# A change to a kernel

A Trainium2 kernel in raw Bass. Each change is traced through the code before it is run; then its result is given, and at the end why.

## The inputs

From the reference program:

~~~python
kernel_name = 'mk_flamingo_gated_d2_seqx_r8_9b69f9'
~~~

The reference program's inputs, by name, type and shape:

~~~text
x: float32 [32, 64, 128]
ctx_1024: float32 [32, 64, 128]
g_xattn: float32 [2]
g_ffn: float32 [2]
L0_xattn_Wq: float32 [128, 128]
L0_xattn_bq: float32 [128]
L0_xattn_Wk: float32 [128, 128]
L0_xattn_bk: float32 [128]
L0_xattn_Wv: float32 [128, 128]
L0_xattn_bv: float32 [128]
L0_xattn_Wo: float32 [128, 128]
L0_xattn_bo: float32 [128]
L0_ffn_Wr: float32 [128, 8]
L0_ffn_W1: float32 [8, 128, 512]
L0_ffn_b1: float32 [8, 512]
L0_ffn_W2: float32 [8, 512, 128]
L0_ffn_b2: float32 [8, 128]
L1_xattn_Wq: float32 [128, 128]
L1_xattn_bq: float32 [128]
L1_xattn_Wk: float32 [128, 128]
L1_xattn_bk: float32 [128]
L1_xattn_Wv: float32 [128, 128]
L1_xattn_bv: float32 [128]
L1_xattn_Wo: float32 [128, 128]
L1_xattn_bo: float32 [128]
L1_ffn_w_gate: float32 [352, 128]
L1_ffn_w_up: float32 [352, 128]
L1_ffn_w_down: float32 [128, 352]
~~~

## The kernel

This version passes the check below. Parts that the changes do not touch are left out, as marked.

~~~python
from contextlib import ExitStack
import numpy as np
import concourse.bass as bass
from concourse import mybir
F32 = mybir.dt.float32
I32 = mybir.dt.int32
ALU = mybir.AluOpType
ACT = mybir.ActivationFunctionType
AX = mybir.AxisListType.X
P = 128
B, S, D = 32, 64, 128
TILES = B * S // P
H, HD = 16, 8
E, FF, TOPK = 8, 512, 2
FC = FF // P
MLP = 352
MT = 3
BLK = 16
FINE = 2.0 ** 22
EPS = 1e-5
G4 = TILES // 4
PAIRS = TILES // 2
WHOLE = PAIRS - 2
LAST = 2 * (PAIRS - WHOLE)
RPT = 2
MOE_TILES = (B * TOPK + E * (RPT - 1)) // RPT
SLOTS = RPT * MOE_TILES
NCOL = max(B, MOE_TILES)
NONE = B
WEXP = FF + FC * D + FC
DFT = 32
SPARE = RPT
ROWS = B + SPARE
RADIX = 64
FAR = 3.0e38
RPC = 4
CODES = SLOTS // RPC
CODE_MAX = RADIX ** RPC - 1
# ... lines 39 to 45 stand in the diff
    ("gate", 4), ("half", TILES), ("wq0", D), ("wq0r", D),
    ("wo0", 2 * D), ("bv_col", 32), ("wo_t", D), ("wr", E), ("iota_e", E), ("iota_s", SLOTS), ("spare", SLOTS), ("iota_j", MOE_TILES), ("before_b", B), ("ones", P),
    ("bcol", 1), ("before_e", E), ("upto_e", E), ("b2", D),
    ("dft", P), ("wq1", D), ("wk1", D), ("wv1", D), ("bias1", 3), ("heads", 15 * H), ("idft_p", P), ("idft_r", P),
    ("iota_t", S), ("dft_g", 2 * P), ("wo1", D), ("idft_o", P), ("bo1", D),
]
COL = {}
_n = 0
for _name, _w in _COLS:
    COL[_name] = (_n, _n + _w)
    _n += _w
NPAR = _n
NPAR_K, NPAR_A = COL["cos"][0], COL["wo0"][0]
class Steps:
    def __init__(self, eng, sem):
        self.eng, self.sem, self.base, self.n = eng, sem, 0, 0
    def at(self, base):
        self.base, self.n = base, 0
    def did(self, ins):
        ins.then_inc(self.sem, 1)
        self.n += 1
        return ins
    def mark(self, ins):
        self.did(ins)
        return self.base + self.n
    def after(self, count):
        self.eng.wait_ge(self.sem, count)
    def settle(self):
        self.eng.wait_ge(self.sem, self.base + self.n)
    def step(self, ins):
        self.did(ins)
        self.settle()
def build(nc, a):
    with ExitStack() as ctx:
# ... lines 80 to 90 left out
        ps = ctx.enter_context(nc.psum_tensor("ps", [P, 8, 512], F32))
# ... lines 92 to 103 left out
        def pc(name, parts=P):
            lo, hi = COL[name]
            return par[0:parts, lo:hi]
# ... lines 107 to 142 left out
        y1 = [carve(27904, 4, P), carve(25600, 4, P)]
        qv, qm, qd, xqT = ([carve(k + 512 * i, 4 * D) for i in range(2)] for k in range(14336, 18432, 1024))
        sg, hh, hq = ([carve(k + 2 * MLP * i, 2, MLP) for i in range(2)] for k in range(0, 12 * MLP, 4 * MLP))
        hm, hd = ([carve(k + 2 * MLP * i, 2 * MLP) for i in range(2)] for k in range(12 * MLP, 20 * MLP, 4 * MLP))
        hT = [carve(7040 + 2 * MT * P * i, 2, MT, P) for i in range(2)]
        stats, mv, ve, rstd = sm(TILES, 6), sm(TILES, 2), sm(TILES), sm(TILES)
        negmean, shift, spare = sm(TILES), sm(TILES), sm(1)
        tg, b64 = sm(4), sm(3, 8)
        mx = [sm(H) for _ in range(2)]
        pooled, lg, lmax, lidx, lidf = sm(B), sm(E), sm(8), sm(8).bitcast(mybir.dt.uint32), sm(2)
        ld, le, lw = sm(1), sm(1), sm(2)
        ls = sm(1)
        oh, mem, wt, wtT = sm(2, E), sm(E), sm(E), sm(B)
        tcol, tend, base2, rank = sm(NCOL), sm(MOE_TILES), sm(E), sm(E)
        slot_t, slot_k, ohs, ohb, ohw = sm(2, E), sm(2), sm(2, SLOTS), sm(SLOTS), sm(SLOTS)
        pk, pk1, packed, experts = sm(SLOTS), sm(CODES), sm(CODES).bitcast(I32), sm(MOE_TILES).bitcast(I32)
        v8, s4 = sm(2, 8), sm(2)
        bo1g = sm(D)
        wmx, wsc, win = sm(NB_W), sm(NB_W), sm(NB_W)
        xmx, xsc, xin = ([sm(4 * D // BLK) for _ in range(2)] for _ in range(3))
        NH = MLP // BLK
        hsc, hin = ([sm(2 * NH) for _ in range(3)] for _ in range(2))
        hmx = [sm(2 * NH, 2)[:, :, 0] for _ in range(3)]
        assert taken[0] <= 2136, taken[0]
        names = """ld_wk ld_par ld_x0 ld_x1 ld_ctx0 ld_ctx1 ld_ctx2 q_raw q_turned ld_rest ld_ctxn ld_wall ld_ffn kbd_first kbd_second kbd_done spare_zero vbd_zero vbd_half hmask_ready bias_rows bias_product bias_ready x_biased gates preloaded
        ve_ready pow_done rstd_ready xn_a xn_a_late dve_a proj rope_half rope_sum v_done v_used tr1 tr1_used
        s_done mx_done s_sub exp_done tp_done pt_done pv_done rl_done an_done at_done at_copied y_done x1_done
        xn_b xn_b_late tr2 tr2_used pool_sums pooled_ready route_mm route_in dve_r ld_ready le_ready experts_ready packed_ready weights_spread wt_ready wt_turned wt_copied b2_done acc_ready
        cf_done cf_used kv_done kv_used bias64_ready
        w0 w1 w2 w3 w4 w5 xg_done h_done hg_done y2_done acc_done
# ... lines 173 to 179 stand in the diff
        w_sem = [m[f"w{i}"] for i in range(6)]
        block = ctx.enter_context(nc.Block())
        scale = float(HD) ** -0.5
        ln = {"pool": 0, "tiles": 0}
        def ln_stats(dve, st, g0, g1):
            for t in range(g0, g1):
                st.did(dve.bn_stats(stats[:, t, :], x[:, t, :]))
            st.settle()
            for t in range(g0, g1):
                dve.bn_aggr(mv[:, t, :], stats[:, t, :]).then_inc(m["ve_ready"], 1)
        def normalise(eng, g0, g1, done, nth):
            eng.wait_ge(m["rstd_ready"], nth)
            for t in range(g0, g1):
                if eng is nc.scalar:
                    ins = eng.activation(xn[:, t, :], x[:, t, :], ACT.Identity, bias=shift[:, t:t + 1], scale=rstd[:, t:t + 1])
                else:
                    ins = eng.tensor_scalar(xn[:, t, :], x[:, t, :], rstd[:, t:t + 1], shift[:, t:t + 1], ALU.mult, ALU.add)
                ins.then_inc(done, 1)
        def powers(pool, g0, g1):
            ln["pool"] += 1
            ln["tiles"] += g1 - g0
            pool.wait_ge(m["ve_ready"], ln["tiles"])
            pool.tensor_scalar(ve[:, g0:g1], mv[:, g0:g1, 1], EPS, None, ALU.add).then_inc(m["pow_done"], 1)
            pool.tensor_scalar(negmean[:, g0:g1], mv[:, g0:g1, 0], -1.0, None, ALU.mult).then_inc(m["pow_done"], 1)
            pool.wait_ge(m["pow_done"], 3 * ln["pool"] - 2)
            pool.tensor_tensor(rstd[:, g0:g1], ve[:, g0:g1], pc("half")[:, g0:g1], ALU.pow).then_inc(m["pow_done"], 1)
            pool.wait_ge(m["pow_done"], 3 * ln["pool"])
            pool.tensor_tensor(shift[:, g0:g1], negmean[:, g0:g1], rstd[:, g0:g1], ALU.mult).then_inc(m["rstd_ready"], 1)
        def blocks(z):
            return z.rearrange("p (n k) -> p n k", k=BLK)
        def spread(z, nblk):
            return z.unsqueeze(2).broadcast_to([P, nblk, BLK])
        def fp4_scale(eng, st, src, nblk, amax, sc, inv, v):
            st.step(eng.tensor_reduce(amax, blocks(src), AX, ALU.max, apply_absolute_value=True))
            st.step(eng.tensor_scalar(sc, amax, FINE / 6.0, FINE * 1e-12, ALU.mult, ALU.max))
            st.step(eng.reciprocal(inv, sc))
            return fp4_shrunk(eng, blocks(v), blocks(src), spread(inv, nblk))
        def fp4_shrunk(eng, out, src, inv):
            return eng.scalar_tensor_tensor(out, src, 1.0 - 2.0 ** -24, inv, ALU.mult, ALU.mult)
# ... lines 219 to 223 left out
        def fp4_unscale(eng, diff, sc, nblk, out):
            return eng.tensor_tensor(blocks(out), blocks(diff), spread(sc, nblk), ALU.mult)
# ... lines 226 to 260 left out
        def _(pool):
# ... lines 262 to 268 left out
            def bias_rows():
                pool.wait_ge(m["ld_rest"], 16)
                pool.tensor_copy(bvrep, pc("bv_col")[:, H:H + 1].broadcast_to([P, P])).then_inc(m["bias_rows"], 1)
                pool.tensor_copy(borow, pc("ident")[:, H:H + 1].broadcast_to([P, P])).then_inc(m["bias_rows"], 1)
            def head_blocks(g):
# ... lines 274 to 276 left out
                for j in range(8):
                    pool.tensor_scalar(kbd[g % 2][:, j, :], cols, hmask[:, j:j + 1], None, ALU.mult).then_inc(m["kbd_done"], 1)
            pool.wait_ge(m["hmask_ready"], 2)
            for r in range(G4 + 2):
# ... lines 281 to 284 left out
                pool.tensor_tensor(dst, rt[r % 2][0], rt[r % 2][1], ALU.add).then_inc(m["rope_sum"], 1)
                if r == 3:
                    bias_rows()
            def bias_added(g):
                pool.wait_ge(m["xn_a_late" if g >= 2 else "xn_a"], 4 * (g % 2) + 4)
                pool.wait_ge(m["bias_ready"], 1)
                pool.tensor_tensor(x[:, 4 * g:4 * g + 4, :], x[:, 4 * g:4 * g + 4, :],
                                   bout.unsqueeze(1).broadcast_to([P, 4, D]), ALU.add).then_inc(m["x_biased"], 1)
            def late_queries(g):
                for j, table in enumerate(("cos", "sin")):
                    pool.wait_ge(m["q_raw"], 2 * (g - 2) + j + 1)
                    pool.tensor_tensor(qraw[g - 2][j], qraw[g - 2][j], pc(table).unsqueeze(1).broadcast_to([P, 8, S]),
                                       ALU.mult).then_inc(m["q_turned"], 1)
                pool.wait_ge(m["q_turned"], 2 * (g - 1))
                pool.tensor_tensor(qT[:, 8 * g:8 * g + 8, :], qraw[g - 2][0], qraw[g - 2][1], ALU.add).then_inc(m["rope_sum"], 1)
# ... lines 300 to 325 left out
            pool.tensor_tensor(blocks(wv), blocks(wnat), spread(win, NB_W), ALU.mult).then_inc(m["wv_ready"], 1)
            gather(6, 7)
            pool.wait_ge(m["wabs_ready"], 1)
            pool.tensor_tensor(blocks(wm), blocks(wm), spread(win, NB_W), ALU.mult).then_inc(m["wm_ready"], 1)
            gather(7, 8)
            pool.wait_ge(m["wm_ready"], 1)
            pool.tensor_scalar(wm, wm, FINE, 1.5, ALU.mult, ALU.max).then_inc(m["wm_ready"], 1)
# ... lines 333 to 346 left out
            def values_added(q):
                pool.wait_ge(m["of_done"], 2 * q + 2)
                pool.tensor_tensor(of1[:, 2 * q:2 * q + 2, :], of1[:, 2 * q:2 * q + 2, :], of2[:, 2 * q:2 * q + 2, :],
                                   ALU.add).then_inc(m["of_ready"], 1)
# ... lines 351 to 372 left out
        def _(act):
# ... lines 374 to 379 left out
            act.activation(tg, pc("gate"), ACT.Tanh).then_inc(m["gates"], 1)
            def values_kept(r):
                act.wait_ge(m["v_done"], r + 1)
                for half in range(2):
# ... lines 384 to 386 left out
                    act.copy(vbd[rows, 4 * r:4 * r + 4, :, lo:lo + HD], src).then_inc(m["v_used"], 1)
            def x_transposed(g):
                act.wait_ge(m["tr1"], g + 1)
                act.copy(xt[:, 512 * g:512 * g + 512], ps[:, 6 + g % 2, :]).then_inc(m["tr1_used"], 1)
# ... lines 391 to 397 left out
            def key_blocks(g, first, last):
# ... lines 399 to 401 left out
                for j in range(first, last):
                    act.activation(kbd[g][:, j, :], cols, ACT.Identity, scale=hmask[:, j:j + 1]).then_inc(m["kbd_second" if g else "kbd_first"], 1)
            def late_projection(g):
                act.wait_ge(m["proj"], G4 + g + 1)
                col = COL["bias0"][0]
                for j in range(2):
                    act.activation(qraw[g - 2][j].rearrange("p b s -> p (b s)"), ps[:, 2 * g + j, :], ACT.Identity,
# ... lines 409 to 417 left out
            def exponent(t):
                act.wait_ge(m["s_sub"], t + 1)
                act.activation(pr[t % 2], ssub[t % 2].rearrange("p h s -> p (h s)"), ACT.Exp, scale=scale).then_inc(m["exp_done"], 1)
            def probs_turned(t):
                for half in range(2):
                    act.wait_ge(m["tp_done"], 2 * t + (half + 1))
                    act.copy(pT[t % 2][:, 4 * half:4 * half + 4, :].rearrange("p a c -> p (a c)"),
                             ps[:, 4 + half, :]).then_inc(m["pt_done"], 1)
            def output_turned(t):
                act.wait_ge(m["at_done"], t + 1)
                act.copy(anT[t % 2], ps[:, 6 + t % 2, 2 * P:3 * P]).then_inc(m["at_copied"], 1)
            def context_turned(g):
                act.wait_ge(m["cf_done"], g + 1)
                act.copy(ctxF[:, 512 * g:512 * g + 512], ps[:, CTX_BANK[g], :]).then_inc(m["cf_used"], 1)
            def tokens_turned(g):
                act.wait_ge(m["tr2"], g + 1)
                act.copy(xt[:, 512 * g:512 * g + 512], ps[:, g, :]).then_inc(m["tr2_used"], 1)
            def kv_turned(n):
                act.wait_ge(m["kv_done"], n + 1)
                z = kf if n < G4 else vf
                act.copy(z[:, 8 * (n % G4):8 * (n % G4) + 8].rearrange("p b c s -> p (b c s)"), ps[:, KV_BANK[n], :]).then_inc(m["kv_used"], 1)
# ... lines 439 to 473 left out
                ins.then_inc(m["hg_done"], 1)
            for j in range(MOE_TILES):
                gelu(j)
                if j == 6:
                    act.wait_ge(m["ld_ffn"], 16)
                    act.activation(wm, wnat, ACT.Abs).then_inc(m["wabs_ready"], 1)
            preload(ACT.Exp)
            def weights_turned(g):
                act.wait_ge(m["wq_tr"], g + 1)
                dst = wdT.rearrange("p c d -> p (c d)") if g == 2 else wguT[:, MT * P * g:MT * P * (g + 1)]
                src = ps[:, 2 + g % 2, 0:MT * P]
                ins = act.activation(dst, src, ACT.Identity, scale=tg[:, 3:4]) if g == 2 else act.copy(dst, src)
                ins.then_inc(m["wq_used"], 1)
            def x_turned(g):
                act.wait_ge(m["xf_done"], g + 1)
                act.copy(xf[:, 512 * g:512 * g + 512], ps[:, 2 * (g % 2), :]).then_inc(m["xf_used"], 1)
            def sums_read(k):
                act.wait_ge(m["hs_done"], k + 1)
                act.copy(cfs[k].rearrange("p k c -> p (k c)"), ps[:, 4 + k, :]).then_inc(m["hs_read"], 1)
            def sums_turned(k):
                act.wait_ge(m["hs_turned"], k + 1)
                act.copy(cfT[k].rearrange("p n c -> p (n c)"), ps[:, 4 + k, 0:2 * P]).then_inc(m["cf_ready"], 1)
            def exp_lead(k):
                act.wait_ge(m["lead_ready"], k + 1)
                act.activation(ec, lead, ACT.Exp).then_inc(m["lead_exp"], 1)
            def turn_gx(k, part):
                act.wait_ge(m["lags_turned"], k + 1)
                act.copy(gx[k][:, part::2], ps[:, 4 + k, 0:P].rearrange("p (t h) -> p t h", h=H)[:, part::2].unsqueeze(3)
                         .broadcast_to([P, TILES // 4, H, HD])).then_inc(m["gx_ready"], 1)
            def y1_turned(g):
# ... lines 504 to 510 stand in the diff
            normalise(act, 0, 4, m["xn_c"], 7)
            x_turned(0)
            normalise(act, 4, 8, m["xn_c"], 8)
            kv_turned(5)
            x_turned(1)
            normalise(act, 8, 12, m["xn_c"], 9)
            normalise(act, 14, 16, m["xn_c"], 10)
            x_turned(2)
            x_turned(3)
            sums_read(0)
            sums_turned(0)
            sums_read(1)
            sums_turned(1)
            exp_lead(0)
            turn_gx(0, 0)
            exp_lead(1)
            turn_gx(0, 1)
            kv_turned(6)
            kv_turned(7)
            turn_gx(1, 0)
            turn_gx(1, 1)
            preload(ACT.Silu)
            y1_turned(0)
            y1_turned(1)
            def turned_x(g):
                act.wait_ge(m["xqt_done"], g + 1)
                if g >= 2:
                    act.wait_ge(m["gu_done"], 2 * (g - 1))
                act.copy(xqT[g % 2], ps[:, 0, :]).then_inc(m["xqt_used"], 1)
            def silu(q):
                act.wait_ge(m["gate_done"], q + 1)
                act.activation(sg[q % 2], ps[:, 1:3, 0:MLP], ACT.Silu).then_inc(m["sg_done"], 1)
            def magnitude(q):
                act.wait_ge(m["hv_done"], q + 1)
                if q >= 2:
                    act.wait_ge(m["hd_done"], q - 1)
                src = hh[q % 2].rearrange("p a n -> p (a n)")
                for cols in [slice(0, 2 * MLP)] if q < PAIRS - 1 else [slice(0, MLP), slice(MLP, 2 * MLP)]:
                    act.activation(hm[q % 2][:, cols], src[:, cols], ACT.Abs, scale=FINE).then_inc(m["hm_done"], 1)
            def x_magnitude(g):
                act.wait_ge(m["xv_done"], g + 1)
# ... lines 552 to 569 stand in the diff
                act.copy(x[:, 2 * q:2 * q + 2, :].rearrange("p t d -> p (t d)"), ps[:, 7, 0:2 * D]).then_inc(m["x4_done"], 1)
            def half_turned(n):
                p, t = WHOLE + n // 2, n % 2
                act.wait_ge(m["ht_done"], WHOLE + n + 1)
                act.copy(hT[p % 2][:, t].rearrange("p k b -> p (k b)"), ps[:, 5 + t, 0:MT * P]).then_inc(m["ht_used"], 1)
            def half_finish(n):
                act.wait_ge(m["dn_done"], WHOLE + n + 1)
                act.copy(x[:, 2 * WHOLE + n, :], ps[:, 1 + n, 0:D]).then_inc(m["x4_done"], 1)
            for q in range(PAIRS):
                if q + 1 < PAIRS:
                    silu(q + 1)
                if q >= 3:
                    finish(q - 3)
                if q in (0, 2, 4):
                    turned_x(q // 2 + 1)
                if q >= 2:
                    act.wait_ge(m["ht_done"], q - 1)
                    act.copy(hT[q % 2].rearrange("p a k b -> p a (k b)"), ps[:, 5:7, 0:MT * P]).then_inc(m["ht_used"], 1)
                magnitude(q)
                if q in (0, 2):
                    x_magnitude(q // 2 + 2)
            finish(WHOLE - 1)
            half_turned(0)
            half_turned(1)
            half_finish(0)
            half_turned(2)
            half_finish(1)
            half_turned(3)
            half_finish(2)
            half_finish(3)
        @block.vector
        def _(dve):
# ... lines 602 to 605 left out
            dve.tensor_reduce(hsum, pc("ident").rearrange("p (h d) -> p h d", d=HD), AX, ALU.add).then_inc(m["hmask_ready"], 1)
            dve.wait_ge(m["hmask_ready"], 1)
            dve.tensor_tensor(hmask, hsum[:, 0:8], hsum[:, 8:H], ALU.add).then_inc(m["hmask_ready"], 1)
            for r in range(G4 + 2):
                if r in (1, 2):
                    dve.wait_ge(x_sem[r - 1], 16)
                    ln_stats(dve, st, 8 * (r - 1), 8 * r)
# ... lines 613 to 616 left out
                for j, table in enumerate(("cos", "sin")):
                    dve.scalar_tensor_tensor(
                        rt[r % 2][j], ps[:, 2 * (r % 2) + j, :].rearrange("p (b s) -> p b s", s=S), par[:, col + j:col + j + 1],
                        pc(table).unsqueeze(1).broadcast_to([P, 8, S]), ALU.add, ALU.mult).then_inc(m["rope_half"], 1)
                if r == 2:
                    dve.wait_ge(m["rope_sum"], 1)
                    dve.wait_ge(m["hmask_ready"], 2)
                    for j in range(4):
                        dve.tensor_scalar(kbd[0][:, j, :], kT[:, 0:8, :].rearrange("p b s -> p (b s)"), hmask[:, j:j + 1], None,
                                          ALU.mult).then_inc(m["kbd_first"], 1)
# ... lines 627 to 646 left out
            def divide(t):
                dve.wait_ge(m["rl_done"], t + 1)
                dve.tensor_tensor(an[t % 2].rearrange("p (h d) -> p h d", d=HD), values_out(t % 2)[:, :, 0:HD],
                                  rl[t % 2].unsqueeze(2).broadcast_to([P, H, HD]), ALU.mult).then_inc(m["an_done"], 1)
            def add_out(t):
                dve.wait_ge(m["y_done"], t + 1)
                dve.wait_ge(m["x_biased"], t // 4 + 1)
                dve.scalar_tensor_tensor(x[:, t, :], ps[:, 6 + t % 2, 3 * P:4 * P], tg[:, 0:1], x[:, t, :],
                                         ALU.mult, ALU.add).then_inc(m["x1_done"], 1)
# ... lines 656 to 659 left out
            for t in range(TILES):
                if t + 2 < TILES:
                    row_max(t + 2)
                if t == 0:
                    dve.wait_ge(m["gates"], 1)
                    dve.wait_ge(m["bias_product"], 1)
                    dve.tensor_scalar(bout, ps[:, 7, 0:D], tg[:, 0:1], None, ALU.mult).then_inc(m["bias_ready"], 1)
# ... lines 667 to 672 left out
                if t in (9, 13, 15):
                    g0, g1 = {9: (0, 8), 13: (8, 12), 15: (12, 15)}[t]
                    dve.wait_ge(m["x1_done"], g1)
                    ln_stats(dve, st, g0, g1)
# ... lines 677 to 680 left out
            ln_stats(dve, st, TILES - 1, TILES)
            sr = Steps(dve, m["dve_r"])
            dve.tensor_scalar(b64, pc("bias1").unsqueeze(2).broadcast_to([P, 3, 8]), float(S), None, ALU.mult).then_inc(m["bias64_ready"], 1)
            def pool_group(g):
                dve.wait_ge(m["tr2_used"], g + 1)
                dve.tensor_reduce(pooled[:, 8 * g:8 * g + 8], xt[:, 512 * g:512 * g + 512].rearrange("p (b s) -> p b s", s=S),
                                  AX, ALU.add).then_inc(m["pooled_ready"], 1)
# ... lines 688 to 693 left out
            sr.step(dve.tensor_scalar(lg[0:B], ps[0:B, 1, 0:E], 1.0 / S, None, ALU.mult))
# ... lines 695 to 700 left out
            dve.tensor_tensor(mem[0:B], oh[0:B, 0, :], oh[0:B, 1, :], ALU.add).then_inc(m["route_in"], 1)
# ... lines 702 to 704 left out
            sr.step(dve.tensor_scalar(tcol[0:E], ps[0:E, 1, 0:NCOL], 1.0 / RPT, (RPT - 1) / (2.0 * RPT), ALU.mult, ALU.add))
            dve.tensor_scalar(tcol[0:E], tcol[0:E], 1.5 * 2 ** 23, 1.5 * 2 ** 23, ALU.add, ALU.subtract).then_inc(m["route_in"], 1)
            dve.wait_ge(m["le_ready"], 1)
            sr.step(dve.tensor_scalar(ls[0:B], le[0:B], 1.0, None, ALU.add))
# ... lines 709 to 711 left out
            sr.step(dve.scalar_tensor_tensor(base2[0:B], ps[0:B, 0, 0:E], float(RPT), rank[0:B], ALU.mult, ALU.add))
            for k in range(2):
                sr.did(dve.tensor_tensor(slot_t[0:B, k, :], oh[0:B, k, :], base2[0:B], ALU.mult))
            sr.settle()
            sr.step(dve.tensor_reduce(slot_k[0:B], slot_t[0:B], AX, ALU.add))
# ... lines 717 to 721 left out
            dve.tensor_tensor(ohb[0:B], ohs[0:B, 0, :], ohs[0:B, 1, :], ALU.add).then_inc(m["route_in"], 1)
            sr.step(dve.tensor_tensor(lw[0:B, 1:2], le[0:B], lw[0:B, 0:1], ALU.mult))
            dve.wait_ge(m["route_mm"], 5)
            sr.step(dve.scalar_tensor_tensor(pk[0:1], ps[0:1, 0, 0:SLOTS], 0.0, pc("spare", 1), ALU.is_equal, ALU.mult))
            sr.step(dve.scalar_tensor_tensor(pk[0:1], ps[0:1, 0, 0:SLOTS], float(NONE), pk[0:1], ALU.add, ALU.add))
            slot = pk[0:1].rearrange("p (j k) -> p j k", k=RPC)
            high = slot[:, :, RPC - 1]
            for k in reversed(range(RPC - 1)):
                sr.step(dve.scalar_tensor_tensor(pk1[0:1], high, float(RADIX), slot[:, :, k], ALU.mult, ALU.add))
                high = pk1[0:1]
            dve.tensor_copy(packed[0:1], pk1[0:1]).then_inc(m["packed_ready"], 1)
            sr.did(dve.tensor_scalar(wt[0:B], oh[0:B, 0, :], lw[0:B, 0:1], None, ALU.mult))
            sr.step(dve.tensor_scalar(ohw[0:B], ohs[0:B, 0, :], lw[0:B, 0:1], None, ALU.mult))
            dve.scalar_tensor_tensor(wt[0:B], oh[0:B, 1, :], lw[0:B, 1:2], wt[0:B], ALU.mult, ALU.add).then_inc(m["wt_ready"], 1)
            dve.scalar_tensor_tensor(ohw[0:B], ohs[0:B, 1, :], lw[0:B, 1:2], ohw[0:B], ALU.mult, ALU.add).then_inc(m["wt_ready"], 1)
# ... lines 737 to 749 left out
            def collect(j, rows):
# ... lines 751 to 753 left out
                for k, b in enumerate(rows):
                    row = acc[:, bass.ds(b, 1), :].rearrange("p a s -> p (a s)")
                    w = wB[:, RPT * j + k:RPT * j + k + 1]
                    dve.scalar_tensor_tensor(row, ps[:, 4 + j % 2, S * k:S * k + S], w, row, ALU.mult, ALU.add).then_inc(m["acc_done"], 1)
            rows = rows_of(0)
            for i in range(CODES):
# ... lines 760 to 766 left out
                if i == 2:
                    sr.settle()
                    sr.step(dve.tensor_scalar(wsc, wmx, FINE / 6.0, FINE * 1e-12, ALU.mult, ALU.max))
                    sr.did(dve.reciprocal(win, wsc))
                if i == 3:
                    sr.settle()
                    dve.tensor_scalar(win, win, 1.0 - 2.0 ** -24, None, ALU.mult).then_inc(m["wsc_ready"], 1)
            dve.wait_ge(m["acc_done"], SLOTS)
            dc = Steps(dve, m["dve_c"])
            def group(z, g):
                return z[:, 4 * g:4 * g + 4, :].rearrange("p t d -> p (t d)")
            def moe_out(g):
                dve.wait_ge(m["x2_tr"], g + 1)
                dve.scalar_tensor_tensor(group(x, g), ps[:, 4 + g % 2, :], tg[:, 1:2], group(x, g),
                                         ALU.mult, ALU.add).then_inc(m["x2_done"], 1)
                dve.wait_ge(m["x2_done"], g + 1)
                ln_stats(dve, dc, 4 * g, 4 * g + 4)
            def products(g):
# ... lines 785 to 788 left out
                for z, k in ((pp, kf[:, rows]), (pq, kf[:, rows, ::-1, :])):
                    dve.tensor_tensor(z[:, rows], qps, k, ALU.mult).then_inc(m["pp_done"], 1)
            def best_lags(k):
# ... lines 792 to 803 left out
                dc.step(dve.scalar_tensor_tensor(sel, rest, -0.5 * FAR, ec, ALU.is_le, ALU.mult))
                dc.step(dve.tensor_reduce(s4, sel, AX, ALU.add))
                dc.step(dve.reciprocal(s4, s4))
                if k:
                    dve.wait_ge(m["lags_turned"], k)
                dve.tensor_tensor(gw, sel, s4.unsqueeze(2).broadcast_to([P, 2, S]), ALU.mult).then_inc(m["lags_ready"], 1)
            def roll_values(q):
                dve.wait_ge(m["kv_used"], G4 + q // 2 + 1)
                dve.wait_ge(m["g_done"], q + 1)
                rows = slice(4 * q, 4 * q + 4)
                for z, (o, v) in enumerate(((of1, vf[:, rows]), (of2, vf[:, rows, ::-1, :]))):
                    gps = ps[:, SPEC_BANK[q % 4], :].rearrange("p (t z u c s) -> p z t u c s", t=2, z=2, u=2, c=2)[:, z]
                    dve.tensor_tensor(o[:, 2 * q:2 * q + 2, :], gps, v, ALU.mult).then_inc(m["of_done"], 1)
            def bias_added(g):
                dve.wait_ge(m["bo_scaled"], 1)
                dve.wait_ge(m["xn_c"], 4 * g + 4 if g < 3 else 14)
                if g == 3:
                    dve.wait_ge(m["xn_c_late"], 2)
                dve.tensor_tensor(x[:, 4 * g:4 * g + 4, :], x[:, 4 * g:4 * g + 4, :],
                                  bo1g.unsqueeze(1).broadcast_to([P, 4, D]), ALU.add).then_inc(m["bo_added"], 1)
            for g in range(G4):
                moe_out(g)
            dve.tensor_scalar(bo1g, pc("bo1"), tg[:, 2:3], None, ALU.mult).then_inc(m["bo_scaled"], 1)
            products(0)
            bias_added(0)
            products(1)
            bias_added(1)
            products(2)
            products(3)
            bias_added(2)
            bias_added(3)
            best_lags(0)
            best_lags(1)
# ... lines 837 to 849 stand in the diff
                if g >= 2:
                    dve.wait_ge(m["xqt_done"], g - 1)
                fp4_scale(dve, dd, xn[:, 4 * g:4 * g + 4, :].rearrange("p t d -> p (t d)"), 4 * D // BLK,
                          xmx[u], xsc[u], xin[u], qv[u]).then_inc(m["xv_done"], 1)
            def x_round(g):
                dve.wait_ge(m["xm_done"], g + 1)
                fp4_round(dve, dd, qv[g % 2], qm[g % 2], qd[g % 2]).then_inc(m["xd_done"], 1)
            def pair_step(q):
                u, w, n3 = q % 2, (q - 1) % 2, q % 3
                if q < PAIRS:
                    dve.wait_ge(m["sg_done"], q + 1)
                    dve.wait_ge(m["gu_done"], q + 1)
                    dve.tensor_tensor(hh[u], sg[u], ps[:, 3:5, 0:MLP], ALU.mult).then_inc(m["hh_done"], 1)
                    if q >= 3:
                        dve.wait_ge(m["hq_done"], q - 2)
                    dve.wait_ge(m["hh_done"], q + 1)
                    flat = hh[u].rearrange("p a n -> p (a n)")
                    k = dd.mark(dve.tensor_reduce(hmx[n3], blocks(flat), AX, ALU.max, apply_absolute_value=True))
                    if q in (1, 3):
                        x_round((q + 3) // 2)
                    if q == 2:
                        x_scale(3)
                    dd.after(k)
                    dd.step(dve.tensor_scalar(hsc[n3], hmx[n3], FINE / 6.0, FINE * 1e-12, ALU.mult, ALU.max))
                    dd.step(dve.reciprocal(hin[n3], hsc[n3]))
                    fp4_shrunk(dve, blocks(flat), blocks(flat), spread(hin[n3], 2 * NH)).then_inc(m["hv_done"], 1)
                    if q == 0:
                        x_scale(2)
                if 1 <= q <= WHOLE:
                    dve.wait_ge(m["hm_done"], q)
                    if q >= 3:
                        dve.wait_ge(m["hq_done"], q - 2)
                    dd.step(fp4_off(dve, hd[w], hm[w], hh[w].rearrange("p a n -> p (a n)")))
                    fp4_off(dve, hd[w], hm[w], hd[w]).then_inc(m["hd_done"], 1)
            def round_half(n):
                p, t = WHOLE + n // 2, n % 2
                u, cols = p % 2, slice(MLP * t, MLP * t + MLP)
                dve.wait_ge(m["hm_done"], p + 1 if p < PAIRS - 1 else p + 1 + t)
                dve.wait_ge(m["hq_done"], p - 1)
                v = hh[u].rearrange("p a n -> p (a n)")[:, cols]
                dd.step(fp4_off(dve, hd[u][:, cols], hm[u][:, cols], v))
# ... lines 891 to 908 stand in the diff
            for n in range(LAST):
                round_half(n)
        @block.tensor
        def _(pe):
            mm, tr = pe.matmul, pe.transpose
            ident = pc("ident")
            def project(r):
                src = ctxT if r < G4 else shaped(xt[:, 0:B * S], (B, S))
                cols = src[:, 8 * (r % G4):8 * (r % G4) + 8, :].rearrange("p b s -> p (b s)")
                if r >= 2:
                    pe.wait_ge(m["rope_half"], 2 * (r - 1))
                w = ("wk0", "wk0r") if r < G4 else ("wq0", "wq0r")
                mm(ps[:, 2 * (r % 2), :], pc(w[0]), cols, start=True, stop=True)
                mm(ps[:, 2 * (r % 2) + 1, :], pc(w[1]), cols, start=True, stop=True).then_inc(m["proj"], 1)
            def values(r):
                if r >= 2:
                    pe.wait_ge(m["v_used"], 2 * (r - 1))
                for k in range(4):
                    for half in range(2):
                        ins = mm(ps[S * half:S * half + S, 4 + r % 2, D * k:D * k + D], ctxT[:, 4 * r + k, :], pc("wv0"),
                                 start=True, stop=True)
                ins.then_inc(m["v_done"], 1)
            def turn(g, src, bank, done):
                for k in range(4):
                    ins = tr(ps[:, bank, P * k:P * k + P], src[:, 4 * g + k, :], ident)
                ins.then_inc(done, 1)
            pe.wait_ge(m["spare_zero"], 1)
            zero = xt[:, B * S:ROWS * S]
            for _ in range(8):
                mm(ps[:, 7, 0:P], zero, zero, start=True, stop=True)
# ... lines 939 to 971 left out
            def keep_clock(n, bank):
                for _ in range(n):
                    mm(ps[:, bank, 3 * P:4 * P], ident, pc("dft"), start=True, stop=True)
            def keys_queries(t):
# ... lines 976 to 978 left out
                elif g == 1:
# ... lines 980 to 994 left out
            def turn_probs(t):
                pe.wait_ge(m["exp_done"], t + 1)
                for half in range(2):
                    if t >= 1:
                        pe.wait_ge(m["pt_done"], 2 * t - 1 + half)
                    elif half == 0:
                        pe.wait_ge(m["q_raw"], 2)
                    for k in range(4):
                        c = P * (4 * half + k)
                        ins = tr(ps[:, 4 + half, P * k:P * k + P], pr[t % 2][:, c:c + P], ident)
# ... lines 1005 to 1017 left out
            def turn_output(t):
                pe.wait_ge(m["an_done"], t + 1)
                tr(ps[:, 6 + t % 2, 2 * P:3 * P], an[t % 2], ident).then_inc(m["at_done"], 1)
# ... lines 1021 to 1023 left out
            def normalised(t):
                if t < 8:
                    pe.wait_ge(m["xn_b"], t + 1)
                elif 12 <= t < TILES - 1:
# ... lines 1028 to 1077 left out
            def frequency_bias(bank, n, rows=slice(0, 8)):
                pe.wait_ge(m["bias64_ready"], 1)
                out = ps[:, bank, :].rearrange("p (b c s) -> p b c s", c=2, s=DFT)[:, rows, 0, 0]
                return mm(out, ident, b64[:, n, rows], start=False, stop=True)
            def context_kv(n, first=0, last=4):
                bank = KV_BANK[n]
                if first == 0:
# ... lines 1085 to 1087 left out
                    elif n == G4 + 2:
                        pe.wait_ge(m["xf_used"], G4)
                    elif n == G4 + 3:
# ... lines 1091 to 1125 left out
            tr(ps[0:E, 3, P:P + B], wt[0:B], pc("ident", B)[:, 0:B]).then_inc(m["wt_turned"], 1)
# ... lines 1127 to 1131 left out
            def hidden(j):
# ... lines 1133 to 1137 left out
                elif j == 1:
# ... lines 1139 to 1142 left out
            def second(j):
# ... lines 1144 to 1147 left out
                elif j == 0:
# ... lines 1149 to 1159 left out
            def turn_weights(g):
                pe.wait_ge(m["wq_ready"], 1)
                pe.wait_ge(*((m["wq_used"], 1) if g == 2 else (m["kv_used"], 2 * G4)))
                for k in range(MT):
                    if g < 2:
                        ins = tr(ps[:, 2 + g % 2, P * k:P * k + P], wv[:, P * (MT * g + k):P * (MT * g + k) + P], ident)
                    else:
                        n = min(P, MLP - P * k)
                        lo = 2 * MT * P + P * k
                        ins = tr(ps[0:n, 2, P * k:P * k + P], wv[:, lo:lo + n], ident)
                ins.then_inc(m["wq_tr"], 1)
            def turn_experts(g):
# ... lines 1172 to 1174 left out
                for k in range(4):
                    ins = tr(ps[:, 4 + g % 2, P * k:P * k + P], acc[:, 8 * g + 2 * k:8 * g + 2 * k + 2, :].rearrange("p b s -> p (b s)"), ident)
# ... lines 1177 to 1201 left out
            def turn_sums(h):
                pe.wait_ge(m["hs_read"], h + 1)
                heads = ident.rearrange("p (n g h) -> p n g h", n=2, g=2)[:, :, :, 0:H]
# ... lines 1205 to 1230 left out
            sum_heads(0)
            context_kv(6, 0, 2)
            turn_sums(0)
            sum_heads(1)
            correlate(0)
            turn_sums(1)
            correlate(1)
            context_kv(6, 2, 4)
            def turn_lags(h):
                pe.wait_ge(m["lags_ready"], h + 1)
                pe.wait_ge(m["cf_ready"], h + 1)
                tr(ps[:, 4 + h, 0:P], gw.rearrange("p b s -> p (b s)"), ident).then_inc(m["lags_turned"], 1)
            def lag_index(t):
                return 2 * (t % 4) + t // 4 % 2
            def spectrum(q):
                pe.wait_ge(m["gx_ready"], q // 2 + 1)
                if q >= 4:
                    pe.wait_ge(m["of_done"], 2 * (q - 3))
                elif q >= 2:
                    pe.wait_ge(m["corr_read"], 2)
                else:
                    pe.wait_ge(m["pp_done"], 2 * G4)
                for k in range(2):
                    ins = mm(ps[:, SPEC_BANK[q % 4], 2 * P * k:2 * P * k + 2 * P], gx[q // 4][:, lag_index(2 * q + k)].rearrange("p h d -> p (h d)"),
                             pc("dft_g"), start=True, stop=True)
                ins.then_inc(m["g_done"], 1)
            def out_product(g):
                pe.wait_ge(m["of_ready"], 2 * g + 2)
                pe.wait_ge(*((m["y1_ready"], g) if g else (m["gx_ready"], 2)))
                for k in range(4):
# ... lines 1261 to 1272 stand in the diff
            spectrum(1)
            turn_lags(1)
            spectrum(2)
            spectrum(3)
            spectrum(4)
            out_product(0)
            spectrum(5)
            out_tokens(0)
            spectrum(6)
            out_product(1)
            spectrum(7)
            turn_weights(0)
            out_tokens(1)
            out_product(2)
            turn_weights(1)
            out_tokens(2)
# ... lines 1289 to 1295 stand in the diff
                    pe.wait_ge(m["xqt_used"], g)
                for k in range(4):
                    ins = tr(ps[:, 0, P * k:P * k + P], qv[g % 2][:, P * k:P * k + P], ident)
                ins.then_inc(m["xqt_done"], 1)
            def product(q, n, done):
                for t in range(2):
                    lo = P * (2 * (q % 2) + t)
                    ins = mm(ps[:, 1 + 2 * n + t, 0:MLP], xqT[(q // 2) % 2][:, lo:lo + P], wguT[:, MT * P * n:MT * P * n + MLP],
                             start=True, stop=True)
                ins.then_inc(done, 1)
            def gate(q):
                pe.wait_ge(m["xqt_used"], q // 2 + 1)
                pe.wait_ge(*((m["sg_done"], q) if q else (m["x3_done"], 2)))
                pe.wait_ge(m["wq_used"], 3)
                product(q, 0, m["gate_done"])
            def up(q):
                pe.wait_ge(*((m["hh_done"], q) if q else (m["y1_ready"], G4)))
                product(q, 1, m["gu_done"])
            def turn_h(q):
                pe.wait_ge(m["hq_done"], q + 1)
                if q:
                    pe.wait_ge(m["ht_used"], q)
                else:
                    pe.wait_ge(m["x3_done"], G4)
                for t in range(2):
                    for k in range(MT):
                        n = min(P, MLP - P * k)
                        ins = tr(ps[0:n, 5 + t, P * k:P * k + P], hq[q % 2][:, t, P * k:P * k + n], ident)
                ins.then_inc(m["ht_done"], 1)
            def down(q):
                if q:
                    pe.wait_ge(m["x4_done"], q)
                mm(ps[:, 7, 0:2 * D], ident, x[:, 2 * q:2 * q + 2, :].rearrange("p t d -> p (t d)"), start=True, stop=False)
                pe.wait_ge(m["ht_used"], q + 1)
                for t in range(2):
                    for k in range(MT):
                        n = min(P, MLP - P * k)
                        ins = mm(ps[:, 7, D * t:D * t + D], hT[q % 2][0:n, t, k, :], wdT[0:n, k, :],
                             start=False, stop=(t == 1 and k == MT - 1))
                ins.then_inc(m["dn_done"], 1)
            def turn_half(n):
                p, t = WHOLE + n // 2, n % 2
                pe.wait_ge(m["hq_last"], n + 1)
                pe.wait_ge(m["ht_used"], WHOLE if n < 2 else WHOLE + n - 1)
                for k in range(MT):
                    w = min(P, MLP - P * k)
                    ins = tr(ps[0:w, 5 + t, P * k:P * k + P], hq[p % 2][:, t, P * k:P * k + w], ident)
                ins.then_inc(m["ht_done"], 1)
            def residual_half(n):
                pe.wait_ge(*((m["sg_done"], PAIRS) if n < 2 else (m["hh_done"], PAIRS)))
                mm(ps[:, 1 + n, 0:D], ident, x[:, 2 * WHOLE + n, :], start=True, stop=False)
            def down_half(n):
                p, t = WHOLE + n // 2, n % 2
                pe.wait_ge(m["ht_used"], WHOLE + n + 1)
                for k in range(MT):
                    w = min(P, MLP - P * k)
# ... lines 1352 to 1358 stand in the diff
            for q in range(PAIRS):
                if q + 1 < PAIRS:
                    up(q + 1)
                if q >= 2:
                    turn_h(q - 2)
# ... lines 1364 to 1369 stand in the diff
                if q == 1:
                    keep_clock(4, 7)
                if q in (1, 3):
                    turn_x((q + 3) // 2)
            turn_half(0)
            residual_half(0)
            residual_half(1)
            turn_half(1)
            down_half(0)
            down_half(1)
            turn_half(2)
            residual_half(2)
            residual_half(3)
            turn_half(3)
            down_half(2)
            down_half(3)
def _constants():
    c = {}
    f = np.float32
    c["ident"] = np.eye(P)
    inv = 1.0 / 10000.0 ** (np.arange(0, HD, 2, dtype=f) / f(HD)).astype(f)
    ang = np.arange(S, dtype=f)[None] * np.tile(np.concatenate([inv, inv]).astype(f), H)[:, None]
    sign = np.where(np.arange(P) % HD < HD // 2, -1.0, 1.0)[:, None]
    c["cos"], c["sin"] = np.cos(ang.astype(np.float64)), np.sin(ang.astype(np.float64)) * sign
    sel = np.zeros((P, P))
    for r in range(P):
        q = r % 32
        h = q // 8 if q < 16 else q - 16 if q < 18 else 0
        sel[32 * (r // 32) + 16 + h, r] = 1.0
    c["sel"] = sel
    c["iota_e"] = np.tile(np.arange(E), (P, 1))
# ... lines 1401 to 1429 left out
    c["idft_p"], c["idft_r"], c["idft_o"] = np.kron(two, ip), np.kron(two, ir), np.kron(two, back)
# ... lines 1431 to 1485 left out
~~~

## The check

Each version is built for the chip and then run in the instruction-level simulator with its race detector on. The run must end, and the outputs must be finite and agree with the reference within bounds. A version can fail by a data race, a semaphore race, a deadlock, NaN or inf, wrong values, a read of memory that it has not written, or a refusal by the build. The simulator fills memory that was never written with NaN and refuses most reads of bytes that still belong to an earlier tile.

## Change 1, to the kernel above

~~~diff
--- before.py
+++ after.py
@@ -39,7 +39,7 @@
 CTX_BANK = (4, 6, 7, 4)
 KV_BANK = (6, 7, 6, 7, 6, 7, 2, 3)
 SPEC_BANK = (0, 1, 6, 7)
-OUT_BANK = (5, 1, 5, 6)
+OUT_BANK = (5, 1, 7, 6)
 TOP4 = 4
 _COLS = [
     ("wk0", D), ("wk0r", D), ("cos", S), ("sin", S), ("bias0", 4), ("wv0", D), ("ident", P),
@@ -173,7 +173,7 @@
         wsc_ready wabs_ready wv_ready wm_ready wq_ready wq_tr wq_used bo_scaled bo_added
         x2_tr x2_done xn_c xn_c_late xf_done xf_used q_done pp_done hs_done hs_read hs_turned cf_ready corr_done corr_read
         dve_c lead_ready lead_exp lags_ready lags_turned gx_ready g_done of_done of_ready
-        y1_done y1_ready o_done x3_done
+        y1_done y1_ready o_done x3_read x3_done
         xn_d xv_done xm_done xd_done xq_done xqt_done xqt_used gate_done gu_done sg_done hh_done hv_done hm_done hd_done hq_done hq_last ht_done ht_used dn_done x4_done out_done dve_d""".split()
         m = {n: ctx.enter_context(nc.semaphore(n)) for n in names}
         x_sem = [m["ld_x0"], m["ld_x1"]]
@@ -504,7 +504,10 @@
                 act.wait_ge(m["y1_done"], g + 1)
                 if g >= 2:
                     act.wait_ge(m["o_done"], g - 1)
-                act.copy(y1[g % 2].rearrange("p a b -> p (a b)"), ps[:, 4, :]).then_inc(m["y1_ready"], 1)
+                act.activation(y1[g % 2].rearrange("p a b -> p (a b)"), ps[:, 4, :], ACT.Identity, scale=tg[:, 2:3]).then_inc(m["y1_ready"], 1)
+            def sum_kept(g):
+                act.wait_ge(m["x3_read"], g + 1)
+                act.copy(x[:, 4 * g:4 * g + 4, :].rearrange("p t d -> p (t d)"), ps[:, OUT_BANK[g], :]).then_inc(m["x3_done"], 1)
             kv_turned(2)
             kv_turned(3)
             kv_turned(4)
@@ -552,18 +555,26 @@
                 if g >= 2:
                     act.wait_ge(m["xd_done"], g - 1)
                 act.activation(qm[g % 2], qv[g % 2], ACT.Abs, scale=FINE).then_inc(m["xm_done"], 1)
+            sum_kept(0)
             weights_turned(0)
+            act.wait_ge(m["x3_done"], 1)
             normalise(act, 0, 4, m["xn_d"], 11)
             y1_turned(2)
+            sum_kept(1)
             weights_turned(1)
             y1_turned(3)
             x_magnitude(0)
+            act.wait_ge(m["x3_done"], 2)
             normalise(act, 4, 8, m["xn_d"], 12)
+            sum_kept(2)
             weights_turned(2)
+            act.wait_ge(m["x3_done"], 3)
             normalise(act, 8, 12, m["xn_d"], 13)
             turned_x(0)
             x_magnitude(1)
+            sum_kept(3)
             silu(0)
+            act.wait_ge(m["x3_done"], 4)
             normalise(act, 12, 16, m["xn_d"], 14)
             def finish(q):
                 act.wait_ge(m["dn_done"], q + 1)
@@ -837,13 +848,14 @@
             for q in range(6):
                 roll_values(q)
             dd = Steps(dve, m["dve_d"])
-            def attention_out(g):
-                dve.wait_ge(m["bo_added"], g + 1)
+            def x_stats(g):
                 dve.wait_ge(m["o_done"], g + 1)
-                dve.scalar_tensor_tensor(group(x, g), ps[:, OUT_BANK[g], :], tg[:, 2:3], group(x, g), ALU.mult, ALU.add).then_inc(m["x3_done"], 1)
-            def x_stats(g):
-                dve.wait_ge(m["x3_done"], g + 1)
-                ln_stats(dve, dd, 4 * g, 4 * g + 4)
+                for k in range(4):
+                    ins = dve.bn_stats(stats[:, 4 * g + k, :], ps[:, OUT_BANK[g], P * k:P * k + P])
+                ins.then_inc(m["x3_read"], 1)
+                dve.wait_ge(m["x3_read"], g + 1)
+                for t in range(4 * g, 4 * g + 4):
+                    dve.bn_aggr(mv[:, t, :], stats[:, t, :]).then_inc(m["ve_ready"], 1)
             def x_scale(g):
                 u = g % 2
                 dve.wait_ge(m["xn_d"], 4 * g + 4)
@@ -891,18 +903,15 @@
                 dd.step(fp4_off(dve, hd[u][:, cols], hm[u][:, cols], hd[u][:, cols]))
                 dve.wait_ge(m["ht_done"], p - 1)
                 fp4_unscale(dve, hd[u][:, cols], hsc[p % 3][:, NH * t:NH * t + NH], NH, hq[u][:, t, :]).then_inc(m["hq_last"], 1)
-            def out_and_stats(g):
-                attention_out(g)
-                x_stats(g)
-            out_and_stats(0)
+            x_stats(0)
             roll_values(6)
             roll_values(7)
-            out_and_stats(1)
+            x_stats(1)
             x_scale(0)
-            out_and_stats(2)
+            x_stats(2)
             x_round(0)
             x_scale(1)
-            out_and_stats(3)
+            x_stats(3)
             x_round(1)
             for q in range(PAIRS):
                 pair_step(q)
@@ -1261,12 +1270,14 @@
                     ins = mm(ps[:, 4, P * k:P * k + P], of1[:, 4 * g + k, :], pc("wo1"), start=True, stop=True)
                 ins.then_inc(m["y1_done"], 1)
             def out_tokens(g):
-                pe.wait_ge(m["y1_ready"], g + 1)
                 if g == 0:
                     pe.wait_ge(m["gx_ready"], 4)
-                elif g < 3:
-                    pe.wait_ge(*((m["of_done"], 12) if g == 1 else (m["x3_done"], 1)))
-                mm(ps[:, OUT_BANK[g], :], pc("idft_o"), y1[g % 2].rearrange("p a b -> p (a b)"), start=True, stop=True).then_inc(m["o_done"], 1)
+                else:
+                    pe.wait_ge(m["of_done"], 12 if g == 1 else 16)
+                pe.wait_ge(m["bo_added"], g + 1)
+                mm(ps[:, OUT_BANK[g], :], ident, x[:, 4 * g:4 * g + 4, :].rearrange("p t d -> p (t d)"), start=True, stop=False)
+                pe.wait_ge(m["y1_ready"], g + 1)
+                mm(ps[:, OUT_BANK[g], :], pc("idft_o"), y1[g % 2].rearrange("p a b -> p (a b)"), start=False, stop=True).then_inc(m["o_done"], 1)
             turn_lags(0)
             context_kv(7)
             spectrum(0)
@@ -1289,7 +1300,7 @@
             out_product(3)
             turn_weights(2)
             out_tokens(3)
-            keep_clock(4, 7)
+            keep_clock(4, 4)
             def turn_x(g):
                 pe.wait_ge(m["xq_done"], g + 1)
                 if g:
@@ -1352,7 +1363,7 @@
                     ins = mm(ps[:, 1 + n, 0:D], hT[p % 2][0:w, t, k, :], wdT[0:w, k, :], start=False, stop=(k == MT - 1))
                 ins.then_inc(m["dn_done"], 1)
             turn_x(0)
-            keep_clock(2, 7)
+            keep_clock(2, 4)
             gate(0)
             up(0)
             gate(1)
@@ -1364,6 +1375,7 @@
                     down(q - 2)
                 if q == 0:
                     turn_x(1)
+                    pe.wait_ge(m["x3_done"], 3)
                     keep_clock(4, 7)
                 if q + 2 < PAIRS:
                     gate(q + 2)
~~~

### Trace

1. The diff, hunk by hunk.
- `OUT_BANK[2]` goes from PSUM bank 5 to bank 7.
- A semaphore `x3_read` is added.
- `y1_turned` scales by `tg[:, 2:3]`. New `sum_kept(g)` copies bank `OUT_BANK[g]` to `x` group g on ScalarE and raises `x3_done`.
- The ScalarE order gains four `sum_kept` calls and four `x3_done` waits before the `xn_d` normalises.
- `attention_out` goes. `x_stats` runs `bn_stats` on PSUM, with `x3_read` on the fourth, then four `bn_aggr`.
- The VectorE call order uses `x_stats` alone.
- `out_tokens` adds `x` by an identity matmul, waits on `bo_added`, and changes its bank waits.
- Two `keep_clock` calls go from bank 7 to 4. The one at q == 0 gains `x3_done >= 3`.

2. Values. The old update was `x = tg2 * (idft_o @ y1) + x`. The new one scales y1 first. `tg[:, 2:3]` is a per-partition scalar; it can be moved through the product if every partition holds the same gate. The same column scales `pc("bo1")`, and its neighbours scale token rows and, in `weights_turned`, weight rows, so it is a broadcast scalar. The two sides agree up to rounding. The bias is already in `x`, because `out_tokens` waits `bo_added >= g + 1`.

3. Accumulation. The identity matmul has `start=True, stop=False` over all 512 columns of the bank; the second has `start=False, stop=True` over the same columns. The Trainium skill's PSUM page says the first clears the written bits and overwrites, and the next adds where bits are set. No other matmul enters that bank between them, since only a wait stands there. The width is 512 fp32, exactly one bank. `down` already multiplies `ident` with fp32 `x` in this way.

4. Was each bank free before `out_tokens`?
- g = 0, bank 5: `gx_ready >= 4` means both `turn_gx(1, ...)` reads ended. Closed.
- g = 1, bank 1: spectra 1 and 5 used it. `roll_values(5)` brings `of_done` to 12, the count awaited.
- g = 2, bank 7: spectra 3 and 7. `roll_values(7)` gives 16, the count awaited.
- g = 3, bank 6: spectrum 6 gives 14, below 16. Covered.

5. Are banks 7 and 4 safe for `keep_clock`? Before bank 4 is written, PE has passed `out_tokens(3)`, which waits `y1_ready >= 4`, so the last ScalarE read of bank 4 is over. `up(0)` writes banks 3 and 4 later on PE, in order. At q == 0 the bank 7 filler waits `x3_done >= 3`, the completion of `sum_kept(2)`. That copy follows `x3_read >= 3`, so VectorE's reads are over too. The q == 1 filler and `down(0)` follow on PE.

6. Other reuse. `gate(0)` writes banks 1 and 2 after `x3_done >= 2`, meaning `sum_kept(1)` has left bank 1, and `wq_used >= 3` frees bank 2 and, for `up(0)`, bank 3. `turn_h(0)` writes banks 5 and 6 after `x3_done >= 4`. ScalarE alone raises `x3_done`, in order 1, 2, 3, 4, so a count names its group.

7. Can VectorE and ScalarE read one bank together? `sum_kept(g)` waits `x3_read >= g + 1`, raised by the fourth `bn_stats` of that group. The first three carry no increment. Does the fourth's completion cover them? The skill's PSUM page calls the VectorE queue strict FIFO, and its vector page says a next op does not start until the pipe empties, though it adds that the drain alone does not make a read-after-write safe. Here a real wait, `dve.wait_ge(m["x3_read"], g + 1)`, stands before `bn_aggr`, and three of the writes also have a later op behind them. This is the least usual form in the diff, as the old helper counted each one. `dd` keeps its own count, so dropping four increments per group leaves its settles exact. `bn_stats` reads fp32 from PSUM, which VectorE may do, and its 128 columns give one token tile's statistics as before.

8. `x` itself. Last writer before: VectorE `bias_added(g)`, seen by PE through `bo_added`. PE reads `x`, then raises `o_done` on the second matmul; VectorE waits on it, then `x3_read`, then ScalarE writes `x`. That chain orders both read and earlier write. `normalise` reads `x` on ScalarE after waits for 1, 2, 3 and 4. `down(0)` reads `x` on PE after `turn_h(0)` waited for 4; `finish` overwrites after `dn_done`. The statistics come from the bank holding the same sum.

9. Is there a cycle? First group: `out_tokens(0)` needs `y1_ready` 1, given before `sum_kept(0)`. `x_stats(0)` follows `roll_values(5)`, and PE runs spectrum 5 before `out_tokens(0)`, so `of_done` 12 comes regardless. `sum_kept(0)` then runs; `weights_turned(0)` needs `turn_weights(0)`, which has no wait on that group.

10. Middle. PE's `out_tokens(1)` needs `y1_ready` 2 and 12. VectorE does rolls 6 and 7, then `x_stats(1)`. ScalarE passes `normalise(0, 4)` once `rstd_ready` 11 follows VectorE's four `bn_aggr`, then `y1_turned(2)` needs `y1_done` 3 and `o_done` 1, both independent of `sum_kept(1)`. `out_tokens(2)` needs 16 and `y1_ready` 3, available. `sum_kept(1)` needs `x3_read` 2, available. `weights_turned(1)` and `y1_turned(3)` follow, the latter after `out_product(3)`.

11. Last. `x_scale(0)` needs `xn_d` 4, done early. `x_stats(2)` needs `o_done` 3. `sum_kept(2)` precedes `turned_x(0)`; that needs PE past `out_tokens(3)`, which needs `y1_ready` 4 from before. `x_scale(1)` needs `xn_d` 8, then `x_stats(3)` gives `x3_read` 4. `silu(0)` needs `gate(0)`, whose `x3_done` 2 is long met. At q == 0 PE waits for 3, issued by ScalarE before `turned_x(0)`. No edge points back.

12. y1 buffers: `y1_turned(2)` and `(3)` overwrite after `o_done` 1 and 2, the second matmul's completion, so both slots are free.

13. Weighing. No access is left unordered, no count falls short and no cycle appears. The riskiest new access is ScalarE's overwrite of `x` group g, closed by `act.wait_ge(m["x3_read"], g + 1)` behind VectorE's `o_done` wait. A small doubt stays on the three uncounted `bn_stats`. The forecast is a pass.

Verdict before the run: it passes the check (chance of passing: 86 in 100).

### Result

The version passed the check. It also gave the right result on a Trainium2 chip.

## Why change 1 passed

A near version failed with a data race:

~~~text
RaceCondition: Single-core race (core 0)
READ(s_x) without proper synchronization with prior op WRITE(s_x) which is Activation instruction #316, but this READ is only synchronized with Activation instructions through #314.
Prior Instruction I-2329 : ACT TensorCopy wait:S[x3_read]>=1 out=[dt.float32@s_x_set:[[2048, 128], [1, 512]]] in=[dt.float32@ps_set+2560:[[4096, 128], [1, 512]]]  update:S[x3_done]++1
[cut]
~~~

From that version to this one:

~~~diff
--- before.py
+++ after.py
@@ -558,4 +558,5 @@
             sum_kept(0)
             weights_turned(0)
+            act.wait_ge(m["x3_done"], 1)
             normalise(act, 0, 4, m["xn_d"], 11)
             y1_turned(2)
@@ -564,7 +565,9 @@
             y1_turned(3)
             x_magnitude(0)
+            act.wait_ge(m["x3_done"], 2)
             normalise(act, 4, 8, m["xn_d"], 12)
             sum_kept(2)
             weights_turned(2)
+            act.wait_ge(m["x3_done"], 3)
             normalise(act, 8, 12, m["xn_d"], 13)
             turned_x(0)
@@ -572,4 +575,5 @@
             sum_kept(3)
             silu(0)
+            act.wait_ge(m["x3_done"], 4)
             normalise(act, 12, 16, m["xn_d"], 14)
             def finish(q):
@@ -1372,4 +1376,5 @@
                 if q == 0:
                     turn_x(1)
+                    pe.wait_ge(m["x3_done"], 3)
                     keep_clock(4, 7)
                 if q + 2 < PAIRS:
~~~

The easiest break is inside ScalarE's own queue. `sum_kept(g)` writes `x` group g and `normalise` soon reads it on the same engine. Issue order does not cover this read. `rstd_ready` comes from the statistics, which are taken from PSUM after `o_done`, so its chain never passes through the copy into `x`. `act.wait_ge(m["x3_done"], 1)` through `4` before the four `xn_d` normalises supply the missing order. ScalarE alone raises `x3_done`, in group order, so each value names one copy.

The near version lacks these four waits. It also lacks PE's `x3_done >= 3` wait before the bank 7 filler, which guards PSUM and not the `s_x` read reported here. Its message names a ScalarE TensorCopy that waits `x3_read>=1`, reads PSUM at element 2560 (bank 5, `OUT_BANK[0]`) and updates `x3_done`: that is `sum_kept(0)`. The read of `s_x` was synchronised only through Activation #314, short of #316. The reader is not named; likely it is `normalise(act, 0, 4, m["xn_d"], 11)`. The same gap for groups 1 to 3 was not run separately.

The rule follows from the message, taken with the reader inferred above: a same-engine read like this one needs a wait or an explicit drain that reaches the write. The Trainium skill's VectorE page agrees that a same-engine read-after-write generally needs a semaphore, and reports one stale ScalarE case, with an accumulator output used as `scale`.

The trace in hindsight. The forecast was right. Step 8 decided it: "`normalise` reads `x` on ScalarE after waits for 1, 2, 3 and 4", with step 6 showing that each count names its group. Step 13 ranked ScalarE's overwrite of `x` as riskiest, while the near version broke at the read that follows; step 8 covered that read without saying why queue order falls short. Step 2 inferred that the gate is the same on every partition from its uses; the filling lines are not printed, and the result supports it for the inputs run. The doubt in step 7 about three uncounted `bn_stats` is settled for the checker by this run, and the chip gave the right result.

To carry over. When a change moves the last write of a buffer onto the engine that next reads it, check that a semaphore wait that reaches that write, or an explicit drain, stands before the read; a wait on statistics computed from another copy of the data does not cover it.
